# Patch tokens, two attention passes and a gated mixture of expert MLPs

A Trainium2 kernel in raw Bass, and a series of changes to it. Each change is traced through the code, then its result is given.

After `prepare_and_tokenize`, `tower` runs a loop of eight trips over pairs of images on every engine, with five layer norms, two attention passes, a projection, a gate and five MLPs per trip. The tensor engine fills a ring of three PSUM banks in the fixed order of `ring_products`, and the scalar and vector engines empty them; `ring.full`, `ring.read` and `ring.room` count those hand-overs. Attention weights go through `prob` into `pv`, which accumulates four heads at a time in `ctx_bank`, and the scalar engine copies each finished group into `cT`. The vector engine and gpsimd share the layer norms, with gpsimd running the Newton steps for the inverse square root. Most other orders use a semaphore in `S` with a starting credit of one trip, so that `at(i, name, n)` waits for event n of trip i.

## The inputs

The reference program's inputs, by name, type and shape:

~~~text
x: float32 [16, 3, 64, 64]
L0_tok_W0: float32 [64, 48]
L0_tok_b0: float32 [64]
L0_tok_W1: float32 [64, 192]
L0_tok_b1: float32 [64]
L0_tok_W2: float32 [64, 768]
L0_tok_b2: float32 [64]
L0_tok_Wf: float32 [192, 192]
L0_tok_bf: float32 [192]
L0_tok_idx0: int32 [4096]
L0_tok_idx1: int32 [1024]
L0_tok_idx2: int32 [256]
L0_attn_w_qkv: float32 [192, 576]
L0_attn_b_qkv: float32 [576]
L0_attn_ln_gamma: float32 [192]
L0_attn_ln_beta: float32 [192]
L0_ffn_ln1_g: float32 [192]
L0_ffn_ln1_b: float32 [192]
L0_ffn_in_w: float32 [576, 192]
L0_ffn_in_b: float32 [576]
L0_ffn_out_w: float32 [192, 192]
L0_ffn_out_b: float32 [192]
L0_ffn_mlp_w1: float32 [192, 768]
L0_ffn_mlp_b1: float32 [768]
L0_ffn_mlp_w2: float32 [768, 192]
L0_ffn_mlp_b2: float32 [192]
L0_ffn_ln2_g: float32 [192]
L0_ffn_ln2_b: float32 [192]
L0_ffn_gate_w: float32 [4, 192]
L0_ffn_gate_b: float32 [4]
L0_ffn_exp_w1: float32 [4, 192, 768]
L0_ffn_exp_b1: float32 [4, 768]
L0_ffn_exp_w2: float32 [4, 768, 192]
L0_ffn_exp_b2: float32 [4, 192]
~~~

## The kernel

This version passes the check below. Parts that the changes do not touch are left out, as marked.

~~~python
from contextlib import ExitStack
import concourse.bass as bass
import numpy as np
from concourse import mybir
F32 = mybir.dt.float32
F32R = mybir.dt.float32r
I32 = mybir.dt.int32
ALU = mybir.AluOpType
ACT = mybir.ActivationFunctionType
AX = mybir.AxisListType
P = 128
B, CH, IMG = 16, 3, 64
GP = 16
PRE = (1, 2, 4)
N = IMG * IMG // GP
L1, L2 = N // 4, N // 16
C0, C1, C2 = (CH * p * p for p in PRE)
EMB = 64
E = 3 * EMB
E2 = E - P
H, D = 12, 16
HP = H // 2
DS = 64
HID = 768
MT = HID // P
NEXP = 4
NMLP = 1 + NEXP
EPS = 1e-5
PAIR = 2
T = PAIR * N
NBLK = T // P
NIT = B // PAIR
MAGIC = float(0x5F3759DF)
NEWTON = 3
BIAS_AT = (0, 32, 64)
def ev(i, per, n):
    return (i + 1) * per + n + 1
class Ring:
    def __init__(self, products, full, read):
        self.full_sem, self.read_sem = full, read
        self.slot = {name: k % len(full) for k, name in enumerate(products)}
        self.nth = {name: k // len(full) for k, name in enumerate(products)}
        self.per = [sum(s == k for s in self.slot.values()) for k in range(len(full))]
    def full(self, i, name):
        s = self.slot[name]
        return self.full_sem[s], ev(i, self.per[s], self.nth[name])
    def read(self, i, name):
        s = self.slot[name]
        return self.read_sem[s], ev(i, self.per[s], self.nth[name])
    def room(self, i, name):
        s = self.slot[name]
        return self.read_sem[s], ev(i, self.per[s], self.nth[name] - 1)
LAG = 3
def ring_products():
    def prepare(a, b):
        return [("qk", a, b, 0), ("qk", a, b, 1), ("v", a, b)] + [(x, a, b, g) for x in "kq" for g in range(3)]
    out = []
    for a in range(2):
# ... lines 59 to 61 left out
        for n in range(12 + LAG):
            out += [("max", a, 1, n)] * (n < 12) + [("score", a, 0, n - LAG)] * (n >= LAG)
        out += [("negmax", a, 1), ("ctx", a, 0, 0), ("ctx", a, 0, 1)]
        out += [("score", a, 1, n) for n in range(12)] + [("ctx", a, 1, 0), ("ctx", a, 1, 1)]
    out += [("ctxT", 0), ("ctxT", 1), ("proj", 0), ("proj", 1)]
    return out + [("split_a", 2), ("split_c", 2), ("split_a", 3), ("split_c", 3), ("gate",)]
def prepare_and_tokenize(nc, a, keep, const):
    with ExitStack() as ctx:
        sb = lambda name, shape, dt=F32: ctx.enter_context(nc.sbuf_tensor(name, shape, dt))
        sem = lambda name: ctx.enter_context(nc.semaphore(name))
        bank = [ctx.enter_context(nc.psum_tensor(f"tok_bank{k}", [P, 512], F32)) for k in range(8)]
# ... lines 73 to 97 left out
        HB = 3
# ... lines 99 to 108 left out
        rows_in, rows_done, ones_done, row_out = sem("rows_in"), sem("rows_done"), sem("ones_done"), sem("row_out")
        block = ctx.enter_context(nc.Block())
        s1, s2 = const["scratch1"], const["scratch2"]
        pieces = []
# ... lines 113 to 244 left out
            def out(step):
                n = order[step]
                if n >= 8:
                    pe.wait_ge(tr_evac, n - 7)
                return bank[n % 8]
# ... lines 250 to 323 left out
            def split(k):
                kind, _, hi, lo, n = pieces[k]
                dve.wait_ge(*part[k])
                dve.tensor_copy(hi, stage[k]).then_inc(hi_done, 1)
                dve.wait_ge(hi_done, k + 1)
                if kind == "wide":
                    dve.tensor_tensor(lo, stage[k], hi.bitcast(F32), ALU.subtract).then_inc(lo_done, 1)
                else:
                    dve.tensor_tensor(hi[E2:P], stage[k][E2:P], hi[E2:P].bitcast(F32), ALU.subtract)\
                       .then_inc(lo_done, 1)
# ... lines 334 to 382 left out
def tower(nc, keep, const, out):
    with ExitStack() as ctx:
        sb = lambda name, shape, dt=F32: ctx.enter_context(nc.sbuf_tensor(name, shape, dt))
        sem = lambda name: ctx.enter_context(nc.semaphore(name))
        pb = lambda name: ctx.enter_context(nc.psum_tensor(name, [P, 512], F32))
        NR, NPROB = 3, 6
        ring_bank = [pb(f"ring{k}") for k in range(NR)]
        ctx_bank = pb("ctx_bank")
        hid_bank = [pb("hid_bank0"), pb("hid_bank1")]
        mlp_bank = [pb("mlp_bank0"), pb("mlp_bank1")]
# ... lines 393 to 399 left out
        qs, ks = sb("qs", [P, 2, H, DS]), sb("ks", [P, 2, H, DS])
        kT = [sb(f"kT{b}", [P, HP, N], F32R) for b in range(2)]
        qT = [sb(f"qT{b}", [P, HP, N], F32R) for b in range(2)]
        v = sb("v", [P, 2, 2, H, 2 * D])
        prob = sb("prob", [P, NPROB, 2, N])
        cT = sb("cT", [P, 2 * T])
        mx = sb("mx", [P, 2, 2, HP])
        ms = sb("ms", [P, 2, 2, 2, HP], F32R)
        msT = sb("msT", [4 * HP, N])
        rsum = sb("rsum", [P, 2, H])
        st, mv = sb("st", [P, NBLK, 6]), sb("mv", [P, NBLK, 2])
# ... lines 411 to 420 left out
        ring = Ring(ring_products(), ring_full, ring_read)
        h_in = sem("h_in")
        stored = sem("stored")
        neg_in = sem("neg_in")
        zeroed = sem("zeroed")
        passed = sem("passed")
        LNP = 1 + 4 * NEWTON
        PER = dict(ln_chain=4 * 5, ln_seed=5, ln_pool=LNP * 5, ln_affine=3, ln_out=5, y_sum=NBLK, h_sum=1,
                   ub=1, res=1, hi_copy=8, qk_hi=8, neg_hi=4, neg_done=4, pv_done=24, cbank_read=12,
                   rs_done=8, gel_done=MT * NMLP, hid_full=MT * NMLP, gl_done=MT * NMLP,
                   down_done=MT * NMLP, acc_read=NMLP, gate_chain=12, gate_exp=1)
        S = {name: sem(name) for name in PER}
        block = ctx.enter_context(nc.Block())
        def at(i, name, n):
            return S[name], ev(i, PER[name], n)
        def credit(eng, *names):
            for name in names:
                eng.sem_inc(S[name], PER[name])
        def slot(name):
            return ring_bank[ring.slot[name]]
        def read_sem(name):
            return ring_read[ring.slot[name]]
        @block.sync
        def _(sp):
            sp.sem_inc(stored, 16)
            sp.sem_inc(neg_in, 4 * 64)
            hd = const["h"].rearrange("(i c p) e -> i p c e", p=P, c=NBLK)
            od = out.rearrange("b n e -> (b n) e").rearrange("(i c p) e -> i p c e", p=P, c=NBLK)
            with sp.Fori(0, NIT) as i:
                src, dst = hd[i], od[i]
                sp.wait_ge(*at(i, "res", -1))
                sp.dma_start(h[:, :, :], src).then_inc(h_in, 16)
                for a in range(2):
                    for b in range(2):
                        sp.wait_ge(*ring.read(i, ("negmax", a, b)))
                        for p in range(2):
                            for r in range(2):
                                row = 64 * p + 3 * D + r
                                sp.dma_start(qT[b][row:row + 1, :, :].bitcast(F32),
                                             msT[(2 * p + r) * HP:(2 * p + r + 1) * HP, :]).then_inc(neg_in, 16)
                sp.wait_ge(*at(i, "acc_read", NMLP - 1))
                sp.dma_start(dst, x[:, :, :]).then_inc(stored, 16)
            sp.wait_ge(stored, 16 * (NIT + 1))
        @block.gpsimd
        def _(pool):
            pool.memset(v[:, :, :, :, :], 0.0).then_inc(zeroed, 1)
            pool.memset(qs[:, :, :, :], 0.0).then_inc(zeroed, 1)
            pool.memset(ks[:, :, :, :], 0.0).then_inc(zeroed, 1)
            pool.wait_ge(zeroed, 3)
            pool.memset(v[:, :, :, :, D:D + 1], 1.0).then_inc(zeroed, 1)
            pool.memset(ks[:, :, :, 3 * D:3 * D + 2], 1.0).then_inc(zeroed, 1)
            credit(pool, "ln_pool", "y_sum", "ub", "res")
            def newton(i, k):
                n = LNP * k
                pool.wait_ge(*at(i, "ln_seed", k))
                pool.sem_inc(passed, 1)
                pool.tensor_scalar(hv[:, :], ve[:, :], -0.5, None, ALU.mult).then_inc(S["ln_pool"], 1)
                for _ in range(NEWTON):
                    pool.wait_ge(*at(i, "ln_pool", n))
                    pool.tensor_tensor(tn[:, :], yn[:, :], yn[:, :], ALU.mult).then_inc(S["ln_pool"], 1)
                    pool.wait_ge(*at(i, "ln_pool", n + 1))
                    pool.tensor_tensor(tn[:, :], tn[:, :], hv[:, :], ALU.mult).then_inc(S["ln_pool"], 1)
                    pool.wait_ge(*at(i, "ln_pool", n + 2))
                    pool.sem_inc(passed, 1)
                    pool.tensor_scalar(tn[:, :], tn[:, :], 1.5, None, ALU.add).then_inc(S["ln_pool"], 1)
                    pool.wait_ge(*at(i, "ln_pool", n + 3))
                    pool.tensor_tensor(yn[:, :], yn[:, :], tn[:, :], ALU.mult).then_inc(S["ln_pool"], 1)
                    n += 4
            with pool.Fori(0, NIT) as i:
                newton(i, 0)
                for blk in range(NBLK):
                    pool.wait_ge(*ring.read(i, ("ctx", 0, blk // 2, blk % 2)))
                    pool.tensor_tensor(y[:, blk], y[:, blk], u[:, blk], ALU.add).then_inc(S["y_sum"], 1)
                for k in (1, 2, 3):
                    newton(i, k)
                pool.wait_ge(*at(i, "ln_out", 3))
                pool.tensor_tensor(u[:, :, :], u[:, :, :],
                                   keep["ob"][:, :].unsqueeze(1).to_broadcast([P, NBLK, E]), ALU.add)\
                    .then_inc(S["ub"], 1)
                newton(i, 4)
                pool.wait_ge(*at(i, "ln_out", 4))
                pool.tensor_tensor(x[:, :, :], x[:, :, :], h[:, :, :], ALU.add).then_inc(S["res"], 1)
        @block.scalar
        def _(act):
            act.wait_ge(zeroed, 5)
            credit(act, "hi_copy", "qk_hi", "cbank_read", "gel_done", "gate_exp")
            def split_hi(i, s):
                name = ("split_a", s)
                act.wait_ge(*ring.full(i, name))
                act.copy(xh[:, :], slot(name)[:, :]).then_inc(S["hi_copy"], 1)
                name = ("split_c", s)
                act.wait_ge(*ring.full(i, name))
                act.copy(xch[0:E2, :], slot(name)[0:E2, :])
                act.copy(xch[E2:P, :], slot(name)[0:E2, :]).then_inc(S["hi_copy"], 1)
            def prepare(i, a, b):
                for half in range(2):
# ... lines 517 to 519 left out
                    for dst, which, off in ((qs, 0, 0), (qs, 0, D), (ks, 1, 0), (ks, 1, 2 * D)):
                        ins = act.copy(dst[:, half, :, off:off + D].bitcast(F32R), src[:, which])
                    ins.then_inc(S["qk_hi"], 1)
                name = ("v", a, b)
                act.wait_ge(*ring.full(i, name))
                act.copy(v[:, b, :, :, 0:D], slot(name)[:, 0:2 * E].rearrange("p (x h d) -> p x h d", x=2, h=H))\
                   .then_inc(read_sem(name), 1)
                for g in range(3):
                    name = ("k", a, b, g)
                    act.wait_ge(*ring.full(i, name))
                    act.copy(kT[b][:, 2 * g:2 * g + 2, :], slot(name)[:, :].rearrange("p (g n) -> p g n", g=2))\
                       .then_inc(read_sem(name), 1)
            def negmax(i, a, b):
                name = ("negmax", a, b)
                act.wait_ge(*ring.full(i, name))
                act.wait_ge(neg_in, 64 * (4 * (i + 1) + 2 * a + b))
                act.copy(msT[:, :], slot(name)[0:4 * HP, 0:N]).then_inc(read_sem(name), 1)
            def exp(i, a, b, n):
                name = ("score", a, b, n)
                act.wait_ge(*ring.full(i, name))
                act.wait_ge(*at(i, "pv_done", 6 * (2 * a + b) + n // 2 - NPROB // 2))
                act.activation(prob[:, n % NPROB], slot(name)[:, :].rearrange("p (g n) -> p g n", g=2), ACT.Exp,
                               scale=float(D) ** -0.5).then_inc(read_sem(name), 1)
            def context(i, a, b, g):
                n = 3 * (2 * a + b) + g
                act.wait_ge(*at(i, "pv_done", 2 * n + 1))
                act.copy(cT[:, g * N:(g + 1) * N], ctx_bank[:, 0:N])\
                   .then_inc(S["cbank_read"], 1)
            def gelu(i, c):
                act.wait_ge(*at(i, "hid_full", c))
                act.wait_ge(*at(i, "down_done", c - 2))
                e, m = c // MT, c % MT
                bias = keep["b1"][:, e * MT + m:e * MT + m + 1]
                act.activation(gh[:, c % 2], hid_bank[c % 2][:, :], ACT.Gelu, bias=bias)
                act.activation(gel[:, c % 2], hid_bank[c % 2][:, :], ACT.Gelu, bias=bias).then_inc(S["gel_done"], 1)
            with act.Fori(0, NIT) as i:
                for a in range(2):
                    split_hi(i, a)
                    prepare(i, a, 0)
                    prepare(i, a, 1)
                    negmax(i, a, 0)
                    for n in range(12):
                        exp(i, a, 0, n)
                        if n in (5, 9):
                            context(i, a, 0, n // 4 - 1)
                    context(i, a, 0, 2)
                    negmax(i, a, 1)
                    for n in range(12):
                        exp(i, a, 1, n)
                        if n in (5, 9):
                            context(i, a, 1, n // 4 - 1)
                    context(i, a, 1, 2)
                for k, rows in enumerate((P, E2)):
                    act.wait_ge(*ring.full(i, ("ctxT", k)))
                    act.copy(cT[0:rows, k * T:(k + 1) * T], slot(("ctxT", k))[0:rows, :])\
                       .then_inc(read_sem(("ctxT", k)), 1)
                split_hi(i, 2)
                for c in range(MT):
                    gelu(i, c)
                split_hi(i, 3)
                act.wait_ge(*at(i, "gate_chain", 1))
                act.activation(ex[:, :, :], ex[:, :, :], ACT.Exp).then_inc(S["gate_exp"], 1)
                for c in range(MT, MT * NMLP):
                    gelu(i, c)
        @block.vector
        def _(dve):
            credit(dve, "ln_chain", "ln_seed", "ln_affine", "ln_out", "h_sum", "neg_hi", "neg_done", "rs_done",
                   "gl_done", "acc_read", "gate_chain")
            for s, n in zip(ring_read, ring.per):
                dve.sem_inc(s, n)
            def stats(i, k, src):
                for blk in range(NBLK):
                    if k == 1:
                        dve.wait_ge(*at(i, "y_sum", blk))
                    ins = dve.bn_stats(st[:, blk, :], src[:, blk, :])
                ins.then_inc(S["ln_chain"], 1)
                dve.wait_ge(*at(i, "ln_chain", 4 * k))
                dve.sem_inc(passed, 1)
                for blk in range(NBLK):
                    ins = dve.bn_aggr(mv[:, blk, :], st[:, blk, :])
                ins.then_inc(S["ln_chain"], 1)
                dve.wait_ge(*at(i, "ln_chain", 4 * k + 1))
                dve.tensor_scalar(ve[:, :], mv[:, :, 1], EPS, None, ALU.add).then_inc(S["ln_chain"], 1)
                dve.wait_ge(*at(i, "ln_chain", 4 * k + 2))
                dve.tensor_scalar(sh[:, :], ve[:, :].bitcast(I32), 1, None, ALU.logical_shift_right)\
                   .then_inc(S["ln_chain"], 1)
                dve.wait_ge(*at(i, "ln_chain", 4 * k + 3))
                dve.tensor_scalar(yn[:, :].bitcast(I32), sh[:, :], -1.0, MAGIC, ALU.mult, ALU.add)\
                   .then_inc(S["ln_seed"], 1)
            def norm(i, k, src, dst, gamma=None, beta=None):
                stats(i, k, src)
                dve.wait_ge(*at(i, "ln_pool", LNP * (k + 1) - 1))
                if gamma is None:
                    for blk in range(NBLK):
                        ins = dve.tensor_scalar(dst[:, blk], src[:, blk], mv[:, blk, 0:1], yn[:, blk:blk + 1],
                                                ALU.subtract, ALU.mult)
                else:
                    for blk in range(NBLK):
                        ins = dve.scalar_tensor_tensor(out=dst[:, blk], in0=src[:, blk], scalar=mv[:, blk, 0:1],
                                                       in1=gamma[:, :], op0=ALU.subtract, op1=ALU.mult)
                    ins.then_inc(S["ln_affine"], 1)
                    dve.wait_ge(*at(i, "ln_affine", {1: 0, 3: 1, 4: 2}[k]))
                    for blk in range(NBLK):
                        ins = dve.scalar_tensor_tensor(out=dst[:, blk], in0=dst[:, blk], scalar=yn[:, blk:blk + 1],
                                                       in1=beta[:, :], op0=ALU.mult, op1=ALU.add)
                ins.then_inc(S["ln_out"], 1)
                dve.wait_ge(*at(i, "ln_out", k))
            def split_lo(i, s):
                for k, (name, hi, lo, rows) in enumerate(((("split_a", s), xh, xl, P), (("split_c", s), xch, xcl, E2))):
                    dve.wait_ge(*at(i, "hi_copy", 2 * s + k))
                    dve.tensor_tensor(lo[:, :], slot(name)[0:rows, :], hi[0:rows, :].bitcast(F32), ALU.subtract)\
                       .then_inc(read_sem(name), 1)
            def prepare(i, a, b):
                for half in range(2):
                    name = ("qk", a, b, half)
                    dve.wait_ge(*at(i, "qk_hi", 2 * (2 * a + b) + half))
                    src = slot(name)[:, 0:2 * E].rearrange("p (x h d) -> p x h d", x=2, h=H)
                    dve.tensor_tensor(qs[:, half, :, 2 * D:3 * D].bitcast(F32R), src[:, 0], qs[:, half, :, 0:D],
                                      ALU.subtract)
                    dve.tensor_tensor(ks[:, half, :, D:2 * D].bitcast(F32R), src[:, 1], ks[:, half, :, 0:D],
                                      ALU.subtract).then_inc(read_sem(name), 1)
                for g in range(3):
                    name = ("q", a, b, g)
                    dve.wait_ge(*ring.full(i, name))
                    dve.tensor_copy(qT[b][:, 2 * g:2 * g + 2, :], slot(name)[:, :].rearrange("p (g n) -> p g n", g=2))\
                       .then_inc(read_sem(name), 1)
            def maximum(i, a, b, n):
                name = ("max", a, b, n)
                dve.wait_ge(*ring.full(i, name))
                dve.tensor_reduce(mx[:, n // HP, n % 2, n % HP // 2 * 2:n % HP // 2 * 2 + 2], slot(name)[:, :].rearrange("p (g n) -> p g n", g=2),
                                  AX.X, ALU.max).then_inc(read_sem(name), 1)
            def negate(i, a, b):
                for n in (9, 10, 11):
                    dve.wait_ge(*ring.read(i, ("max", a, b, n)))
                dve.tensor_scalar(ms[:, :, :, 0, :], mx[:, :, :, :], -1.0, None, ALU.mult).then_inc(S["neg_hi"], 1)
                dve.wait_ge(*at(i, "neg_hi", 2 * a + b))
                for half in range(2):
                    ins = dve.scalar_tensor_tensor(out=ms[:, half, :, 1, :], in0=mx[:, half], scalar=-1.0,
                                                   in1=ms[:, half, :, 0, :].bitcast(F32), op0=ALU.mult,
                                                   op1=ALU.subtract)
                ins.then_inc(S["neg_done"], 1)
            def context(i, a, b):
                for half in range(2):
                    name = ("ctx", a, b, half)
                    dve.wait_ge(*ring.full(i, name))
                    src = slot(name)[:, 0:3 * P].rearrange("p (h d) -> p h d", d=2 * D)
                    dve.reciprocal(rsum[:, half, :], src[:, :, D]).then_inc(S["rs_done"], 1)
                    dve.wait_ge(*at(i, "rs_done", 2 * (2 * a + b) + half))
                    dve.tensor_tensor(y[:, 2 * b + half, :].rearrange("p (h d) -> p h d", d=D), src[:, :, 0:D],
                                      rsum[:, half, :].unsqueeze(2).to_broadcast([P, H, D]), ALU.mult)\
                       .then_inc(read_sem(name), 1)
            def gelu_lo(i, c):
                dve.wait_ge(*at(i, "gel_done", c))
                dve.tensor_tensor(gl[:, c % 2], gel[:, c % 2], gh[:, c % 2].bitcast(F32), ALU.subtract)\
                   .then_inc(S["gl_done"], 1)
            def gate(i):
                chain, step = S["gate_chain"], iter(range(12))
                def after(ins):
                    ins.then_inc(chain, 1)
                    dve.wait_ge(*at(i, "gate_chain", next(step)))
                dve.wait_ge(*ring.full(i, ("gate",)))
                dve.tensor_copy(lg[:, :, :], slot(("gate",))[:, 0:NBLK * NEXP].rearrange("p (c e) -> p c e", c=NBLK))\
                   .then_inc(read_sem(("gate",)), 1)
                dve.wait_ge(*ring.read(i, ("gate",)))
                l_j = lg[:, :, :].unsqueeze(2).to_broadcast([P, NBLK, NEXP, NEXP])
                l_e = lg[:, :, :].unsqueeze(3).to_broadcast([P, NBLK, NEXP, NEXP])
# ... lines 686 to 702 left out
            def expert_sum(i, e):
                dve.wait_ge(*at(i, "down_done", MT * (e + 1) - 1))
                dve.wait_ge(*at(i, "acc_read", e - 1))
                for blk in range(NBLK):
                    src = mlp_bank[blk // 2][:, (blk % 2) * E:(blk % 2 + 1) * E]
                    ins = dve.scalar_tensor_tensor(out=x[:, blk], in0=src, scalar=comb[:, blk, e - 1:e],
                                                   in1=x[:, blk], op0=ALU.mult, op1=ALU.add)
                ins.then_inc(S["acc_read"], 1)
            with dve.Fori(0, NIT) as i:
                dve.wait_ge(h_in, 16 * i + 16)
                norm(i, 0, h, u)
                for a in range(2):
# ... lines 715 to 759 left out
        def _(pe):
            credit(pe, "pv_done", "hid_full", "down_done")
            for s, n in zip(ring_full, ring.per):
                pe.sem_inc(s, n)
            def split(i, s, src):
                pe.wait_ge(*ring.room(i, ("split_c", s)))
                name = ("split_a", s)
                pe.wait_ge(*ring.room(i, name))
                for blk in range(NBLK):
                    mm = pe.transpose(slot(name)[:, blk * P:(blk + 1) * P], src[:, blk, 0:P], ident[:, :])
                mm.then_inc(ring_full[ring.slot[name]], 1)
                name = ("split_c", s)
                for blk in range(NBLK):
                    mm = pe.transpose(slot(name)[0:E2, blk * P:(blk + 1) * P], src[:, blk, P:E], ident[:, :])
                mm.then_inc(ring_full[ring.slot[name]], 1)
            def bias_of(q, c0, c1):
                return keep["ones"][q:q + 2, :], keep["bias"][q:q + 2, c0:c1]
            def tokens_by(o, blk, wh, wl, wc, bias):
                t = slice(blk * P, (blk + 1) * P)
                pe.matmul(o, *bias, start=True, stop=False)
                pe.matmul(o, xh[:, t], wh, start=False, stop=False)
                pe.matmul(o, xh[:, t], wl, start=False, stop=False)
                pe.matmul(o, xl[:, t], wh, start=False, stop=False)
                pe.matmul(o, xch[:, t], wc, start=False, stop=False)
                return pe.matmul(o, xcl[:, t], wc[0:E2], start=False, stop=True)
            def prepare(i, a, b):
# ... lines 786 to 788 left out
                    pe.wait_ge(*ring.room(i, name))
                    tokens_by(slot(name)[:, 0:2 * E], 2 * b + half, wh[:, 0:2 * E], wl[:, 0:2 * E], wc[:, 0:2 * E],
                              bias_of(BIAS_AT[a], 0, 2 * E)).then_inc(ring_full[ring.slot[name]], 1)
                name = ("v", a, b)
                pe.wait_ge(*ring.room(i, name))
                for half in range(2):
                    mm = tokens_by(slot(name)[:, half * E:(half + 1) * E], 2 * b + half, wh[:, 2 * E:], wl[:, 2 * E:],
                                   wc[:, 2 * E:], bias_of(BIAS_AT[a], 2 * E, 3 * E))
                mm.then_inc(ring_full[ring.slot[name]], 1)
                for half in range(2):
                    pe.wait_ge(*ring.read(i, ("qk", a, b, half)))
                for x_, src in (("k", ks), ("q", qs)):
                    for g in range(3):
                        name = (x_, a, b, g)
                        pe.wait_ge(*ring.room(i, name))
                        for k in range(4):
                            hp, half = 2 * g + k // 2, k % 2
                            mm = pe.transpose(slot(name)[:, k * P:(k + 1) * P],
                                              src[:, half, 2 * hp:2 * hp + 2, :].rearrange("p h d -> p (h d)"),
                                              ident[:, :])
                        mm.then_inc(ring_full[ring.slot[name]], 1)
            def maximum(i, a, b, n):
                name, half, g, p = ("max", a, b, n), n // HP, n % HP // 2, n % 2
                r = slice(64 * p, 64 * p + 3 * D)
                if n == 0:
                    for k in range(3):
                        pe.wait_ge(*ring.read(i, ("q", a, b, k)))
                pe.wait_ge(*ring.room(i, name))
                for k in range(2):
                    mm = pe.matmul(slot(name)[:, k * N:(k + 1) * N], qT[b][r, 2 * g + k, half * P:(half + 1) * P],
                                   kT[b][r, 2 * g + k, :], start=True, stop=True)
                mm.then_inc(ring_full[ring.slot[name]], 1)
            def negmax(i, a, b):
                name = ("negmax", a, b)
                pe.wait_ge(*at(i, "neg_done", 2 * a + b))
                pe.wait_ge(*ring.room(i, name))
                for half in range(2):
                    mm = pe.transpose(slot(name)[0:4 * HP, half * P:(half + 1) * P],
                                      ms[:, half].rearrange("p a r h -> p (a r h)").bitcast(F32), ident[:, :])
                mm.then_inc(ring_full[ring.slot[name]], 1)
            def score(i, a, b, n):
                name, g, kb, p = ("score", a, b, n), n // 4, n // 2 % 2, n % 2
                r = slice(64 * p, 64 * p + 3 * D + 2)
                if n == 0:
                    pe.wait_ge(neg_in, 64 * (4 * (i + 1) + 2 * a + b + 1))
                pe.wait_ge(*ring.room(i, name))
                for k in range(2):
                    mm = pe.matmul(slot(name)[:, k * N:(k + 1) * N], kT[b][r, 2 * g + k, kb * P:(kb + 1) * P],
                                   qT[b][r, 2 * g + k, :], start=True, stop=True)
                mm.then_inc(ring_full[ring.slot[name]], 1)
            def pv(i, a, b, w):
                g, kb = w // 2, w % 2
                n = 3 * (2 * a + b) + g
                if w == 0:
                    pe.wait_ge(*ring.read(i, ("v", a, b)))
                if kb == 0:
                    pe.wait_ge(*at(i, "cbank_read", n - 1))
                for k in range(2):
                    pe.wait_ge(*ring.read(i, ("score", a, b, 2 * w + k)))
                for j in range(4):
                    mm = pe.matmul(ctx_bank[32 * j:32 * j + 32, 0:N],
                                   v[:, b, kb, 4 * g + j, :], prob[:, (2 * w + j % 2) % NPROB, j // 2, :],
                                   start=(kb == 0), stop=(kb == 1))
                mm.then_inc(S["pv_done"], 1)
            def context(i, a, b):
                pe.wait_ge(*at(i, "cbank_read", 3 * (2 * a + b) + 2))
                for half in range(2):
                    name = ("ctx", a, b, half)
                    pe.wait_ge(*ring.room(i, name))
                    for g in range(3):
                        mm = pe.transpose(slot(name)[:, g * P:(g + 1) * P],
                                          cT[:, g * N + half * P:g * N + (half + 1) * P], ident[:, :])
                    mm.then_inc(ring_full[ring.slot[name]], 1)
            def up(i, c):
                e, m = c // MT, c % MT
                w = slice(m * P, (m + 1) * P)
                if m == 0 and e < 2:
                    pe.wait_ge(*ring.read(i, ("split_a", 2 + e)))
                    pe.wait_ge(*ring.read(i, ("split_c", 2 + e)))
                pe.wait_ge(*at(i, "gel_done", c - 2))
                o = hid_bank[c % 2][:, :]
                wh, wl, wc = keep["w1_h"][:, e, w], keep["w1_l"][:, e, w], keep["w1_c"][:, e, w]
                pe.matmul(o, wh, xh[:, :], start=True, stop=False)
                pe.matmul(o, wh, xl[:, :], start=False, stop=False)
                pe.matmul(o, wl, xh[:, :], start=False, stop=False)
                pe.matmul(o, wc, xch[:, :], start=False, stop=False)
                pe.matmul(o, wc[0:E2], xcl[:, :], start=False, stop=True).then_inc(S["hid_full"], 1)
# ... lines 876 to 891 left out
            with pe.Fori(0, NIT) as i:
                for a in range(2):
                    pe.wait_ge(*at(i, "ln_out", 3 * a))
                    split(i, a, u if a == 0 else y)
                    for part in "ac":
                        pe.wait_ge(*ring.read(i, ("split_" + part, a)))
                    prepare(i, a, 0)
                    for n in range(12):
                        maximum(i, a, 0, n)
                    prepare(i, a, 1)
                    negmax(i, a, 0)
                    for n in range(12 + LAG):
                        if n < 12:
                            maximum(i, a, 1, n)
                        if n >= LAG:
                            score(i, a, 0, n - LAG)
                            if (n - LAG) % 2 and n - LAG >= 3:
                                pv(i, a, 0, (n - LAG - 3) // 2)
                    pv(i, a, 0, 5)
                    negmax(i, a, 1)
                    context(i, a, 0)
                    for n in range(12):
                        score(i, a, 1, n)
                        if n % 2 and n >= 3:
                            pv(i, a, 1, (n - 3) // 2)
                    pv(i, a, 1, 5)
                    context(i, a, 1)
                for half in range(2):
                    pe.wait_ge(*ring.read(i, ("ctx", 1, 1, half)))
                for k in (1, 0):
                    pe.wait_ge(*ring.room(i, ("ctxT", k)))
                for k, c0, c1 in ((0, 0, P), (1, P, E)):
                    name = ("ctxT", k)
                    for blk in range(NBLK):
                        mm = pe.transpose(slot(name)[0:c1 - c0, blk * P:(blk + 1) * P], y[:, blk, c0:c1], ident[:, :])
                    mm.then_inc(ring_full[ring.slot[name]], 1)
                for k in range(2):
                    pe.wait_ge(*ring.read(i, ("ctxT", k)))
                for j in range(2):
                    name = ("proj", j)
                    pe.wait_ge(*ring.room(i, name))
                    for k in range(2):
                        blk = 2 * j + k
                        o = slot(name)[:, k * E:(k + 1) * E]
                        pe.matmul(o, cT[:, blk * P:(blk + 1) * P], keep["ow_a"][:, :], start=True, stop=False)
                        mm = pe.matmul(o, cT[0:E2, T + blk * P:T + (blk + 1) * P], keep["ow_c"][:, :],
                                       start=False, stop=True)
                    mm.then_inc(ring_full[ring.slot[name]], 1)
                for j in range(2):
                    pe.wait_ge(*ring.read(i, ("proj", j)))
                split(i, 2, x)
                for c in range(MT + 1):
                    if c < MT:
                        up(i, c)
# ... lines 946 to 949 left out
                for part in "ac":
                    pe.wait_ge(*ring.read(i, ("split_" + part, 3)))
                name = ("gate",)
                pe.wait_ge(*ring.room(i, name))
# ... lines 954 to 963 left out
def build(nc, a, out):
    const = {
        "scratch1": nc.dram_tensor("scratch1", [L1 * GP, B * C1], F32, kind="Internal").ap(),
        "scratch2": nc.dram_tensor("scratch2", [L2 * GP, B * C2], F32, kind="Internal").ap(),
        "h": nc.dram_tensor("h_tokens", [B * N, E], F32, kind="Internal").ap(),
# ... lines 969 to 980 left out
    with ExitStack() as ctx:
        keep = {name: ctx.enter_context(nc.sbuf_tensor("keep_" + name, shape, dt))
# ... lines 983 to 985 left out
def interpolation(length):
    pos = (np.arange(N, dtype=np.float32) + np.float32(0.5)) * np.float32(length / N) - np.float32(0.5)
    pos = np.clip(pos, 0.0, length - 1).astype(np.float32)
    i0 = np.floor(pos).astype(np.int64)
    i1 = np.minimum(i0 + 1, length - 1)
    w = (pos - i0).astype(np.float32)
    m = np.zeros((length, N), np.float32)
    m[i0, np.arange(N)] += np.float32(1.0) - w
    m[i1, np.arange(N)] += w
    return m
def kernel(**inputs):
# ... lines 997 to 1036 left out
    aps = {k: nc.dram_tensor("in_" + k, v.shape, mybir.dt.from_np(v.dtype), kind="ExternalInput").ap()
           for k, v in put.items()}
    out = nc.dram_tensor("out", (B, N, E), F32, kind="ExternalOutput").ap()
# ... lines 1040 to 1043 left out
~~~

## The check

Each version is built for the chip and then run in the instruction-level simulator with its race detector on. The run must end, and the outputs must be finite and agree with the reference within bounds. A version can fail by a data race (a PSUM bank conflict among them), a semaphore race, a deadlock, NaN or inf, wrong values, a read of memory that it has not written, or a refusal by the build. The simulator fills memory that was never written with NaN and refuses most reads of bytes that still belong to an earlier tile.

## Change 1, to the kernel above

~~~diff
--- before.py
+++ after.py
@@ -543,7 +543,7 @@
             def context(i, a, b, g):
                 n = 3 * (2 * a + b) + g
                 act.wait_ge(*at(i, "pv_done", 2 * n + 1))
-                act.copy(cT[:, g * N:(g + 1) * N], ctx_bank[:, 0:N])\
+                act.copy(cT[:, g * N:(g + 1) * N], ctx_bank[:, (n % 2) * N:(n % 2 + 1) * N])\
                    .then_inc(S["cbank_read"], 1)
             def gelu(i, c):
                 act.wait_ge(*at(i, "hid_full", c))
@@ -560,13 +560,13 @@
                     negmax(i, a, 0)
                     for n in range(12):
                         exp(i, a, 0, n)
-                        if n in (5, 9):
+                        if n in (7, 11):
                             context(i, a, 0, n // 4 - 1)
                     context(i, a, 0, 2)
                     negmax(i, a, 1)
                     for n in range(12):
                         exp(i, a, 1, n)
-                        if n in (5, 9):
+                        if n in (7, 11):
                             context(i, a, 1, n // 4 - 1)
                     context(i, a, 1, 2)
                 for k, rows in enumerate((P, E2)):
@@ -811,8 +811,9 @@
                 name, half, g, p = ("max", a, b, n), n // HP, n % HP // 2, n % 2
                 r = slice(64 * p, 64 * p + 3 * D)
                 if n == 0:
-                    for k in range(3):
-                        pe.wait_ge(*ring.read(i, ("q", a, b, k)))
+                    for x_ in "kq":
+                        for k in range(3):
+                            pe.wait_ge(*ring.read(i, (x_, a, b, k)))
                 pe.wait_ge(*ring.room(i, name))
                 for k in range(2):
                     mm = pe.matmul(slot(name)[:, k * N:(k + 1) * N], qT[b][r, 2 * g + k, half * P:(half + 1) * P],
@@ -842,11 +843,11 @@
                 if w == 0:
                     pe.wait_ge(*ring.read(i, ("v", a, b)))
                 if kb == 0:
-                    pe.wait_ge(*at(i, "cbank_read", n - 1))
+                    pe.wait_ge(*at(i, "cbank_read", n - 2))
                 for k in range(2):
                     pe.wait_ge(*ring.read(i, ("score", a, b, 2 * w + k)))
                 for j in range(4):
-                    mm = pe.matmul(ctx_bank[32 * j:32 * j + 32, 0:N],
+                    mm = pe.matmul(ctx_bank[32 * j:32 * j + 32, (n % 2) * N:(n % 2 + 1) * N],
                                    v[:, b, kb, 4 * g + j, :], prob[:, (2 * w + j % 2) % NPROB, j // 2, :],
                                    start=(kb == 0), stop=(kb == 1))
                 mm.then_inc(S["pv_done"], 1)
@@ -917,7 +918,8 @@
                     pv(i, a, 1, 5)
                     context(i, a, 1)
                 for half in range(2):
-                    pe.wait_ge(*ring.read(i, ("ctx", 1, 1, half)))
+                    for b in range(2):
+                        pe.wait_ge(*ring.read(i, ("ctx", 1, b, half)))
                 for k in (1, 0):
                     pe.wait_ge(*ring.room(i, ("ctxT", k)))
                 for k, c0, c1 in ((0, 0, P), (1, P, E)):
~~~

The change places successive pv groups in alternate halves of ctx_bank, relaxes pv's cbank_read wait to n - 2, moves the scalar engine's context calls to exp steps 7 and 11, and adds ring waits. Two things are to be checked: whether pv's matmuls stay clear of the act.copy that reads ctx_bank, and whether the pv_done and cbank_read waits can all be met in program order.

`ctx_bank` is `[P, 512]` in F32, 2048 bytes per partition, so both halves lie in one PSUM bank. `pv` for group n = 1 (w = 2) waits for `cbank_read` event -1, a count of 12 in the first trip, which `credit` alone supplies, and for the reads of scores 4 and 5. The scalar engine's copy of group 0 stands after `exp` step 7 and waits for `pv_done` event 1, the last matmul of w = 1. These waits leave the copy, on columns 0:256 of all 128 partitions, unordered against the w = 2 matmul with j = 0, on columns 256:512 of partitions 0-31. The Trainium skill's page "PSUM — Partial Sum Buffer" calls two engines on one bank and quadrant at once a collision, disjoint columns included.

Score 7 is issued before w = 2, `exp` 7 needs w = 0, and context g = 0 needs w = 1. `exp` 11 needs w = 2, and context g = 1 needs w = 3. Every wait can be met, and the first copy of `ctx_bank` races the next group's matmul.

Verdict: it fails with a data race.

Result: the version failed with a data race.

~~~text
PsumBankConflict: PSUM bank conflict (core 0): Activation READ(ctx_bank) and the earlier PE WRITE(ctx_bank) both use PSUM bank 3, partitions 0-31, and nothing orders them: the earlier instruction is PE instruction #337 and engine Activation is only synchronized with PE instructions through #336. Two engines may not access one 2048-byte PSUM bank within the same 32-partition quadrant at the same time, reads included and whether or not their bytes overlap (here partitions 0-31 on PE and 0-127 on Activation): the bank is one single-ported RAM per partition and the hardware does not arbitrate. On trn2 the NEFF runs to completion and NRT reports TRAINIUM_NC_ERROR_TYPE_PSUM_COLLISION (NRT_EXEC_COMPLETED_WITH_ERR, code 1004), a colliding read can return corrupted data and a colliding Activation or DVE write is mostly dropped; measured for every pairing of a PE write, an Activation read or write and a DVE read or write in one block, clean across quadrants and across banks. Order the two with a semaphore wait, or put them on different banks. (neuron-cc's scheduler fences such pairs, in a pass concourse does not run; Tile serializes the accesses to each PSUM bank.)
[cut]
~~~

## Change 2, to the kernel above

This one passes the check and is taken as given; a later change starts from it.

~~~diff
--- before.py
+++ after.py
@@ -593,8 +593,8 @@
                         dve.wait_ge(*at(i, "y_sum", blk))
                     ins = dve.bn_stats(st[:, blk, :], src[:, blk, :])
                 ins.then_inc(S["ln_chain"], 1)
+                dve.wait_ge(h_in, 16)
                 dve.wait_ge(*at(i, "ln_chain", 4 * k))
-                dve.sem_inc(passed, 1)
                 for blk in range(NBLK):
                     ins = dve.bn_aggr(mv[:, blk, :], st[:, blk, :])
                 ins.then_inc(S["ln_chain"], 1)
~~~

## Change 3, on top of change 2

~~~diff
--- before.py
+++ after.py
@@ -846,8 +846,8 @@
                 for k in range(2):
                     pe.wait_ge(*ring.read(i, ("score", a, b, 2 * w + k)))
                 for j in range(4):
-                    mm = pe.matmul(ctx_bank[32 * j:32 * j + 32, 0:N],
-                                   v[:, b, kb, 4 * g + j, :], prob[:, (2 * w + j % 2) % NPROB, j // 2, :],
+                    mm = pe.matmul(ctx_bank[32 * j:32 * j + 32, (n % 2) * N:(n % 2 + 1) * N],
+                                   v[:, b, kb, 4 * g + j, :], prob[:, (2 * w + j // 2) % NPROB, j % 2, :],
                                    start=(kb == 0), stop=(kb == 1))
                 mm.then_inc(S["pv_done"], 1)
             def context(i, a, b):
@@ -917,7 +917,8 @@
                     pv(i, a, 1, 5)
                     context(i, a, 1)
                 for half in range(2):
-                    pe.wait_ge(*ring.read(i, ("ctx", 1, 1, half)))
+                    for b in range(2):
+                        pe.wait_ge(*ring.read(i, ("ctx", 1, b, half)))
                 for k in (1, 0):
                     pe.wait_ge(*ring.room(i, ("ctxT", k)))
                 for k, c0, c1 in ((0, 0, P), (1, P, E)):
~~~

The change makes pv write the half of ctx_bank chosen by n % 2, swaps the roles of j // 2 and j % 2 in its prob index, and adds waits on two earlier ctx products. Two things are to be checked: whether the scalar engine's context copies the columns of ctx_bank that pv wrote, and whether each prob operand belongs to head 4 * g + j of v.

`pv` writes columns `(n % 2) * N:(n % 2 + 1) * N` of `ctx_bank`, while the scalar engine's `context` copies `ctx_bank[:, 0:N]`. For a = b = 0 and g = 1, n is 1: the matmuls fill columns 256:512 and the copy takes columns 0:256. Those still hold group 0, because `start=(kb == 0)` clears written-bits and not data, as the Trainium skill's page "PSUM — Partial Sum Buffer" states. The `cbank_read` and `pv_done` waits keep the accesses in turn, so there is no race, but every odd group copies the preceding group's heads into `cT`.

Score step 2 * w + p, plane k, uses rows from 64 * p of pair 2 * g + k, which is head 4 * g + 2 * k + p. Head 4 * g + j needs p = j % 2 and k = j // 2. The new index takes p = j // 2 and k = j % 2, so j = 1 gets the weights of head 4 * g + 2 and j = 2 those of 4 * g + 1. This second fault acts already at n = 0. Both flow through `cT` into `y`, and the output values are wrong.

Verdict: it gives wrong values.

Result: the version gave wrong values.

~~~text
output 0 (16, 256, 192): relative error 1.003e+00 (under 2e-2 is asked for); farthest at (15, 81, 51): 14.665838241577148 for -15.245962142944336
~~~

## Change 4, to the kernel above

~~~diff
--- before.py
+++ after.py
@@ -473,7 +473,7 @@
             def newton(i, k):
                 n = LNP * k
                 pool.wait_ge(*at(i, "ln_seed", k))
-                pool.sem_inc(passed, 1)
+                pool.wait_ge(h_in, 16)
                 pool.tensor_scalar(hv[:, :], ve[:, :], -0.5, None, ALU.mult).then_inc(S["ln_pool"], 1)
                 for _ in range(NEWTON):
                     pool.wait_ge(*at(i, "ln_pool", n))
@@ -481,7 +481,7 @@
                     pool.wait_ge(*at(i, "ln_pool", n + 1))
                     pool.tensor_tensor(tn[:, :], tn[:, :], hv[:, :], ALU.mult).then_inc(S["ln_pool"], 1)
                     pool.wait_ge(*at(i, "ln_pool", n + 2))
-                    pool.sem_inc(passed, 1)
+                    pool.wait_ge(h_in, 16)
                     pool.tensor_scalar(tn[:, :], tn[:, :], 1.5, None, ALU.add).then_inc(S["ln_pool"], 1)
                     pool.wait_ge(*at(i, "ln_pool", n + 3))
                     pool.tensor_tensor(yn[:, :], yn[:, :], tn[:, :], ALU.mult).then_inc(S["ln_pool"], 1)
@@ -543,7 +543,7 @@
             def context(i, a, b, g):
                 n = 3 * (2 * a + b) + g
                 act.wait_ge(*at(i, "pv_done", 2 * n + 1))
-                act.copy(cT[:, g * N:(g + 1) * N], ctx_bank[:, 0:N])\
+                act.copy(cT[:, g * N:(g + 1) * N], ctx_bank[:, (n % 2) * N:(n % 2 + 1) * N])\
                    .then_inc(S["cbank_read"], 1)
             def gelu(i, c):
                 act.wait_ge(*at(i, "hid_full", c))
@@ -560,7 +560,7 @@
                     negmax(i, a, 0)
                     for n in range(12):
                         exp(i, a, 0, n)
-                        if n in (5, 9):
+                        if n in (7, 11):
                             context(i, a, 0, n // 4 - 1)
                     context(i, a, 0, 2)
                     negmax(i, a, 1)
@@ -811,8 +811,9 @@
                 name, half, g, p = ("max", a, b, n), n // HP, n % HP // 2, n % 2
                 r = slice(64 * p, 64 * p + 3 * D)
                 if n == 0:
-                    for k in range(3):
-                        pe.wait_ge(*ring.read(i, ("q", a, b, k)))
+                    for x_ in "kq":
+                        for k in range(3):
+                            pe.wait_ge(*ring.read(i, (x_, a, b, k)))
                 pe.wait_ge(*ring.room(i, name))
                 for k in range(2):
                     mm = pe.matmul(slot(name)[:, k * N:(k + 1) * N], qT[b][r, 2 * g + k, half * P:(half + 1) * P],
@@ -917,7 +918,8 @@
                     pv(i, a, 1, 5)
                     context(i, a, 1)
                 for half in range(2):
-                    pe.wait_ge(*ring.read(i, ("ctx", 1, 1, half)))
+                    for b in range(2):
+                        pe.wait_ge(*ring.read(i, ("ctx", 1, b, half)))
                 for k in (1, 0):
                     pe.wait_ge(*ring.room(i, ("ctxT", k)))
                 for k, c0, c1 in ((0, 0, P), (1, P, E)):
~~~

The change swaps newton's passed increments for h_in waits, makes the scalar engine's context read ctx_bank by n % 2, moves its b = 0 calls to exp steps 7 and 11, and adds ring waits. Two things are to be checked: whether context reads the half of ctx_bank that pv wrote for that n, and whether the pv_done and cbank_read waits can be met in program order.

`pv` writes `ctx_bank[32 * j:32 * j + 32, 0:N]` for every group, odd n included. The scalar engine's `context` reads `(n % 2) * N:(n % 2 + 1) * N`. For n = 0 the two agree. For a = b = 0 and g = 1, n is 1, and the copy reads columns 256:512, beside what `pv` wrote. `prepare_and_tokenize` took eight banks named `tok_bank{k}`; `tower` takes eight again, three for the ring and then `ctx_bank`, the fourth. PSUM has eight banks, so that upper half still belongs to `tok_bank3`, and the simulator refuses the read. A chip would carry old bank contents into `cT`.

Context g = 0 follows `exp` 7 and waits for `pv` w = 1. Score 7 is issued before w = 2, whose wait for `cbank_read` event 0 that copy satisfies. `exp` 11 needs w = 2, and context g = 1 then waits for `pv_done` event 3, from w = 3, issued after score 9. No circle forms, so the first trip reaches the copy for n = 1 and breaks at that read of `ctx_bank`.

Verdict: it reads memory that it has not written, or goes out of bounds.

Result: the version read memory that it had not written, or went out of bounds.

~~~text
RuntimeError: Attempt to read data for psum tensor ctx_bank (id: 12) accessed memory that's potentially conflicting with
  - tok_bank3 (line 72, 
~~~

## Change 5, to the kernel above

~~~diff
--- before.py
+++ after.py
@@ -811,8 +811,9 @@
                 name, half, g, p = ("max", a, b, n), n // HP, n % HP // 2, n % 2
                 r = slice(64 * p, 64 * p + 3 * D)
                 if n == 0:
-                    for k in range(3):
-                        pe.wait_ge(*ring.read(i, ("q", a, b, k)))
+                    for x_ in "kq":
+                        for k in range(3):
+                            pe.wait_ge(*ring.read(i, (x_, a, b, k)))
                 pe.wait_ge(*ring.room(i, name))
                 for k in range(2):
                     mm = pe.matmul(slot(name)[:, k * N:(k + 1) * N], qT[b][r, 2 * g + k, half * P:(half + 1) * P],
@@ -917,7 +918,8 @@
                     pv(i, a, 1, 5)
                     context(i, a, 1)
                 for half in range(2):
-                    pe.wait_ge(*ring.read(i, ("ctx", 1, 1, half)))
+                    for b in range(2):
+                        pe.wait_ge(*ring.read(i, ("ctx", 1, b, half)))
                 for k in (1, 0):
                     pe.wait_ge(*ring.room(i, ("ctxT", k)))
                 for k, c0, c1 in ((0, 0, P), (1, P, E)):
~~~

The tensor engine's maximum now waits for the reads of the k products as well as the q products, and the wait before the ctxT transposes covers ctx products of both b values. Two things are to be checked: whether the k reads can all be signalled before any max product is issued, and whether the added ("ctx", 1, 0, half) counts are reached without the ctxT transposes.

In `ring_products`, `prepare` lists three k products and then three q products, and the ring has `NR` = 3 slots. Product ("q", a, b, g) therefore takes the slot of ("k", a, b, g), and `ring.room` for it waits for that k product's read. The tensor engine passes these waits in `prepare(i, a, b)`, which stands ahead of `maximum(i, a, b, 0)` for both b. The read is raised by the scalar engine's copy into `kT`, behind `ring.full` of the k product, and its `prepare(i, a, 1)` precedes `negmax(i, a, 0)`. The k reads are signalled before any max product of that (a, b) is issued.

The ring order puts ("ctx", 1, 0, 0) and ("ctx", 1, 0, 1) directly before the twelve scores of b = 1. Score 1 is three places after the first and score 2 three after the second, so their `ring.room` waits are for exactly those two reads. The tensor engine passes both inside its b = 1 score loop, well ahead of the `ctxT` transposes. The counts only grow, so the added waits find them already reached.

Verdict: it passes the check.

Result: the version passed the check.

## Change 6, on top of change 5

~~~diff
--- before.py
+++ after.py
@@ -543,7 +543,7 @@
             def context(i, a, b, g):
                 n = 3 * (2 * a + b) + g
                 act.wait_ge(*at(i, "pv_done", 2 * n + 1))
-                act.copy(cT[:, g * N:(g + 1) * N], ctx_bank[:, 0:N])\
+                act.copy(cT[:, g * N:(g + 1) * N], ctx_bank[:, (n % 2) * N:(n % 2 + 1) * N])\
                    .then_inc(S["cbank_read"], 1)
             def gelu(i, c):
                 act.wait_ge(*at(i, "hid_full", c))
@@ -560,7 +560,7 @@
                     negmax(i, a, 0)
                     for n in range(12):
                         exp(i, a, 0, n)
-                        if n in (5, 9):
+                        if n in (7, 11):
                             context(i, a, 0, n // 4 - 1)
                     context(i, a, 0, 2)
                     negmax(i, a, 1)
@@ -847,7 +847,7 @@
                 for k in range(2):
                     pe.wait_ge(*ring.read(i, ("score", a, b, 2 * w + k)))
                 for j in range(4):
-                    mm = pe.matmul(ctx_bank[32 * j:32 * j + 32, 0:N],
+                    mm = pe.matmul(ctx_bank[32 * j:32 * j + 32, (n % 2) * N:(n % 2 + 1) * N],
                                    v[:, b, kb, 4 * g + j, :], prob[:, (2 * w + j % 2) % NPROB, j // 2, :],
                                    start=(kb == 0), stop=(kb == 1))
                 mm.then_inc(S["pv_done"], 1)
~~~

The change makes pv and the scalar engine's context use the half of ctx_bank chosen by n % 2, and moves the context calls for b = 0 to exp steps 7 and 11. Two things are to be checked: whether writer and reader pick the same half for every n, and whether pv's cbank_read waits at n - 1 and exp's pv_done waits can be met in program order.

Both functions compute `n = 3 * (2 * a + b) + g`, and both take columns `(n % 2) * N:(n % 2 + 1) * N`. Even groups use 0:256 and odd groups 256:512 on either side. The halves share one bank, but `pv` with `kb == 0` waits for `cbank_read` event n - 1, the copy of the preceding group, and the copy of group n waits for `pv_done` event 2 * n + 1, its last matmul. The tensor and scalar engines thus use the bank strictly in turn. `start=True` acts on the bank only after the preceding group has been read. Writer and reader agree for every n.

For b = 0, score 7 is issued just before `pv` w = 2, which waits for context g = 0 behind `exp` 7. `exp` 7 needs w = 0 and that copy needs w = 1, both issued earlier. Score 11 is issued just before w = 4, which waits for context g = 1 behind `exp` 11. `exp` 11 needs w = 2, and the copy needs w = 3, issued after score 9. For b = 1 the copies stay at 5 and 9, needing w = 1 and w = 3. Each wait is met.

Verdict: it passes the check.

Result: the version passed the check.
